# A change to a kernel

A Trainium2 kernel in raw Bass. Each change is traced through the code before it is run; then its result is given, and at the end why.

## The inputs

From the reference program:

~~~python
kernel_name = 'mk_adaln_d1_jaxref_r8_2f0ffc'
~~~

The reference program's inputs, by name, type and shape:

~~~text
L0_attn_x: float32 [4, 1024, 128]
L0_attn_Wq: float32 [128, 128]
L0_attn_Wk: float32 [32, 128]
L0_attn_Wv: float32 [32, 128]
L0_attn_Wo: float32 [128, 128]
L0_attn_q_norm_w: float32 [8]
L0_attn_k_norm_w: float32 [8]
L0_ffn_W1: float32 [8, 128, 512]
L0_ffn_b1: float32 [8, 512]
L0_ffn_W2: float32 [8, 512, 128]
L0_ffn_b2: float32 [8, 128]
L0_c: float32 [4, 128]
L0_wmod: float32 [128, 768]
~~~

## The kernel

This version passes the check below. Parts that the changes do not touch are left out, as marked.

~~~python
from contextlib import ExitStack
import numpy as np
import concourse.bass as bass
from concourse import mybir
ALU = mybir.AluOpType
ACT = mybir.ActivationFunctionType
F32 = mybir.dt.float32
BF16 = mybir.dt.bfloat16
I32 = mybir.dt.int32
AX = mybir.AxisListType
P = 128
NB, SEQ, D = 4, 1024, 128
NH, NKV, HD = 16, 4, 8
REP = NH // NKV
NQK = NH + NKV
NE, DFF = 8, 512
NC = DFF // P
QB = 512
TU = QB // P
TB = SEQ // P
NPIECE = 3
KR = NPIECE * NPIECE * HD
CAP = 30.0
SCALE = float(HD) ** -0.5
LN_EPS, RMS_EPS = 1e-5, 1e-6
QKVW = (NH + 2 * NKV) * HD
VW = 32
RING = 4
LAG = 2
KB_OF = (TU, 2 * TU)
SLOTS_OF = (NKV * KB_OF[0], NKV * KB_OF[1])
SLOTS = sum(SLOTS_OF)
assert SLOTS % RING == 0 and SLOTS_OF[0] % RING == 0
SETUP_USES = 1 + NB
PREP = ["stat", "root", "xn", "lnT", "qkv0", "qkv1", "square", "rms", "rroot", "heads", "spin_q", "spin_k",
        "qT", "qT2", "kT", "kT2"]
WITH_BANK = {"lnT", "qkv0", "qkv1", "qT", "kT", "turn", "oT", "wo", "rank", "hsT", "ffn", "w8", "b2"}
STEPS = (2 * QB + NE * (P - 1)) // P
QUARTERS = -(-STEPS // TU)
WROW = 2 * DFF + NC
WRING = 4
LEAD = 2
NOW = 7
def prep_items(back):
    return [(what, 0, back) for what in PREP]
CHAIN = ["oT", "wo", "stat2", "root2", "xn2", "pick", "pick2", "rank", "place", "steps"]
def slot_shape(qb, l):
    kv, kb = divmod(l, KB_OF[qb])
    d = kb - TU * qb
    return kv, kb, max(d, 0) * P, d >= 0
def quarter_steps(q):
    return min(TU, STEPS - TU * q)
def experts(steps, following):
    out = []
    ahead = steps + following
    for j, (u, back) in enumerate(steps):
        items = []
        if u == 0 and j == 0:
            items.append(("hsT", 0, back))
        if u == STEPS - 1 and j + 1 < len(steps):
            items.append(("hsT", 0, steps[j + 1][1]))
        if (u + 1) % TU == 0 and u + 1 < STEPS:
            items.append(("hsT", (u + 1) // TU, back))
        items.append(("ffn", u, back))
        if j + LEAD < len(ahead):
            items.append(("weights", *ahead[j + LEAD]))
        if u == STEPS - 1:
            items.append(("end", 0, back))
        out.append(items)
    return out
EARLY = [(u, 2) for u in range(NOW, STEPS)]
LATE = [(u, 2) for u in range(STEPS)] + [(u, 1) for u in range(NOW)]
LATEST = [(u, back) for back in (2, 1) for u in range(STEPS)]
FIRST = [(u, 1) for u in range(NOW)]
TAIL = [(u, 1) for u in range(STEPS)]
def shift(steps):
    return [(u, back - 1) for u, back in steps[:LEAD]]
def plan(kind, qb):
    nkb, n = KB_OF[qb], SLOTS_OF[qb]
    at = [[] for _ in range(n)]
    def put(slot, *items):
        at[min(slot, n - 1)] += items
    def along(count, first, last):
        long = [QB - slot_shape(qb, l)[2] for l in range(first, last)]
        ends = np.cumsum(long)
        return [first + int(np.searchsorted(ends, (j + 0.5) * ends[-1] / count)) for j in range(count)]
    for k in range(NKV - 1):
        put((k + 1) * nkb + LAG, ("turn", k, 0))
    if (kind, qb) == ("first", 0):
        for slot, item in zip(along(len(PREP), 0, 12), prep_items(-1)):
            put(slot, item)
        put(13, ("stacks", 0, -1), ("v", 0, -1))
        return at
    if qb == 0:
        put(0, ("stacks", 0, -1))
        put(8, ("v", 0, -1))
    elif kind != "last":
        for back, first, last in ((-1, 2, 15), (-2, 15, 30)):
            for slot, item in zip(along(len(PREP), first, last), prep_items(back)):
                put(slot, item)
        put(18, ("stacks", 0, -1))
        put(30, ("v", 0, -1))
    put(LAG, ("turn", NKV - 1, 1))
    for what, slot in zip(CHAIN, (3, 3, 4, 5, 6, 7, 7, 8, 9, 9) if qb else (3, 3, 4, 5, 6, 7, 7, 8, 9, 9)):
        put(slot, (what, 0, 1))
    for t in range(TU):
        put(10 + t, ("scatter", t, 1))
    put(14, ("sorted", 0, 1))
    if qb and kind != "first":
        for t in range(TU):
            put(t, ("gather", t, 3))
        put(2, ("w8", 0, 3))
        put(6, ("b2", 0, 3))
    following = shift(EARLY)
    if kind == "first":
        steps, first, last = FIRST, 18, n
        put(12, ("weights", 0, 1), ("weights", 1, 1))
    elif qb == 0:
        steps, first, last = EARLY, 0, n
        following = shift(LATE)
    elif kind == "mid":
        steps, first, last = LATE, 0, n
    else:
        steps, first, last = LATEST, 0, n
        following = []
    for slot, items in zip(along(len(steps), first, last), experts(steps, following)):
        put(slot, *items)
        if qb and items[-1][0] == "end" and items[-1][2] == 2:
            for t in range(TU):
                put(slot + 2 + t, ("gather", t, 2))
            put(slot + 8, ("w8", 0, 2), ("b2", 0, 2))
    return at
PLAN = {
    (kind, qb): plan(kind, qb) for kind in ("first", "mid", "last") for qb in range(2)
}
def tail():
    out = [("turn", NKV - 1, 1)]
    out += [("gather", t, 2) for t in range(TU)]
    out += [(what, 0, 1) for what in CHAIN]
    out += [("weights", u, 1) for u in range(LEAD)]
    out += [("scatter", t, 1) for t in range(TU)]
    out += [("sorted", 0, 1), ("w8", 0, 2), ("b2", 0, 2)]
    for items in experts(TAIL, []):
        out += items
    out += [("gather", t, 1) for t in range(TU)] + [("w8", 0, 1), ("b2", 0, 1)]
    return out
PLAN_TAIL = tail()
for phase_of in (("first", 1), ("mid", 1)):
    banked = [i for slot in PLAN[phase_of] for i in slot if i[0] in WITH_BANK]
    assert banked[-1] == ("ffn", NOW - 1, 1)
def uses(items):
    return sum(i[0] in WITH_BANK for i in items)
def uses_of(p):
    return sum(uses(s) for s in p)
USES_SETUP = SETUP_USES + uses(prep_items(0))
USES = {kind: uses_of(PLAN[kind, 0]) + uses_of(PLAN[kind, 1]) for kind in ("first", "mid", "last")}
assert USES["mid"] % 2 == 0
def use_base(kind, qb, i):
    if kind == "setup":
        return 0
    base = USES_SETUP + (uses_of(PLAN[kind, 0]) if qb == 1 else 0)
    if kind == "mid":
        base += USES["first"] + i * USES["mid"]
    if kind in ("last", "tail"):
        base += USES["first"] + (NB - 2) * USES["mid"] + (USES["last"] if kind == "tail" else 0)
    return base
def slot_base(b, qb):
    return b * SLOTS + qb * SLOTS_OF[0]
def diagonals(qb, l):
    return sum(slot_shape(qb, i)[3] for i in range(l))
def unit_of(b, qb, back):
    half = (qb - back) % 2
    return b - (back - qb + half) // 2, half, 2 * b + qb - back
def spread(ap, axis, n):
    shape = list(ap.shape)
    assert shape[axis] == 1
    shape[axis] = n
    return ap.broadcast_to(tuple(shape))
def wait(eng, sem, value):
    if isinstance(value, int) and value <= 0:
        return
    eng.wait_ge(sem, value)
CHAIN_LOOP = 178
def adaln_block(nc, x, wqkv, wo, q_w, k_w, weights, b2, c, wmod, rope, out, chain_counts):
    ctx = ExitStack()
    with ctx:
        def sb(name, shape, dt=F32):
            return ctx.enter_context(nc.sbuf_tensor(name, shape, dt))
        def ps(name, shape, dt=F32):
            return ctx.enter_context(nc.psum_tensor(name, shape, dt))
        def sem(name):
            return ctx.enter_context(nc.semaphore(name))
# ... lines 193 to 207 left out
        Q = [sb(f"q_stack{i}", [KR, NH, QB], BF16) for i in range(2)]
        K = [sb(f"k_stack{i}", [KR, i + 1, NKV, QB], BF16) for i in range(2)]
        V = [sb(f"v_pad{i}", [P, KB_OF[i], NKV, VW]) for i in range(2)]
# ... lines 211 to 243 left out
        near = sb("near", [P, TU, NE], I32)
        w8 = sb("w8", [P, 2, TU, NE])
        w8_t = sb("w8_t", [NE, QB])
        before2 = sb("before2", [P, P])
# ... lines 248 to 264 left out
        w_row = sb("w_row", [P, 2, QUARTERS * TU], I32)
        h_sorted = sb("h_sorted", [P, STEPS, D])
        h2_t = sb("h2_t", [P, 2, QB])
        h1 = sb("h1", [P, 2, NC, P])
# ... lines 269 to 274 left out
        q_dram = nc.dram_tensor("q_dram", (NB, 2, NPIECE, HD, NH, QB), BF16, kind="Internal").ap()
        k_dram = nc.dram_tensor("k_dram", (NB, 2, NPIECE, HD, NKV, QB), BF16, kind="Internal").ap()
        h_dram = [nc.dram_tensor(f"h_dram{i}", (STEPS * P, D), F32, kind="Internal").ap() for i in range(2)]
        y_dram = [nc.dram_tensor(f"y_dram{i}", (STEPS * P, D), F32, kind="Internal").ap() for i in range(2)]
        s_alone = sem("s_alone")
        s_small = sem("s_small")
        s_x0 = sem("s_x0")
# ... lines 282 to 319 left out
        def ds(i, n):
            return slice(i, i + n) if isinstance(i, int) else bass.ds(i, n)
        STORES = 2 * NPIECE
        LOADS = (NPIECE + 1, NPIECE + 2)
        CONSTS = 14
        block = ctx.enter_context(nc.Block())
        @block.sync
        def _(sp):
# ... lines 328 to 336 left out
            sp.dma_start(x_all[:, TU:, :], xt[:, TU:, :]).then_inc(s_x, 16)
            sp.dma_start(b2_sb[:, :], b2).then_inc(s_b2, 16)
            sp.wait_ge(s_zero, 1)
            for i in range(2):
                sp.dma_start(h_dram[i].rearrange("(s p) d -> p s d", p=P), spread(y_sb[:, 0, 0:1, :], 1, STEPS)) \
                    .then_inc(s_h_zero, 16)
            def store_pieces(b, half):
                sp.wait_ge(s_split, 2 * (2 * b + half) + 2)
                sp.sem_inc(s_alone, 1)
                for i in range(NPIECE):
                    for dst, src in ((k_dram, k_pieces), (q_dram, q_pieces)):
                        dst = dst[ds(b, 1), half, i, :, :, :].rearrange("a d h t -> h (a d) t")
                        sp.dma_start(dst, src[:, i, :]).then_inc(s_stored, 16)
            def load_stacks(b, qb):
                sp.wait_ge(s_stored, 16 * STORES * (2 * b + qb + 1))
                sp.sem_inc(s_alone, 1)
                wait(sp, s_scored, 2 * (slot_base(b, 0) if qb else slot_base(b, 0) - SLOTS_OF[1]))
                sp.sem_inc(s_alone, 1)
                for half in range(qb + 1):
                    src = k_dram[ds(b, 1), half, :, :, :, :].rearrange("a j d h t -> a (j d) (h t)")
                    sp.dma_start(K[qb][:, half, :, :], spread(src, 0, NPIECE)).then_inc(s_stack[qb], 16)
                for i in range(NPIECE):
                    src = q_dram[ds(b, 1), qb, i, :, :, :].rearrange("a d h t -> a d (h t)")
                    rows = slice(i * NPIECE * HD, (i + 1) * NPIECE * HD)
                    sp.dma_start(Q[qb][rows, :, :], spread(src, 0, NPIECE)).then_inc(s_stack[qb], 16)
            xo = out.rearrange("b (t p) d -> p (b t) d", p=P)
            def store_out(b, qb):
                sp.wait_ge(s_sum, 2 * b + qb + 2)
                sp.sem_inc(s_alone, 1)
                here = ds(b * TB + qb * TU, TU)
                sp.dma_start(xo[:, here, :], x_all[:, here, :]).then_inc(s_out, 16)
            def load_sorted(qb, unit):
                sp.wait_ge(s_scattered, 16 * 2 * TU * (unit + 1))
                sp.sem_inc(s_alone, 1)
                wait(sp, s_turned, QUARTERS * unit)
                sp.sem_inc(s_alone, 1)
                sp.dma_start(h_sorted[:, :, :], h_dram[qb].rearrange("(s p) d -> p s d", p=P)).then_inc(s_sorted, 16)
            def store_y(qb, unit, q):
                sp.wait_ge(s_y_free, QUARTERS * unit + q + 1)
                sp.sem_inc(s_alone, 1)
                if q == 0:
                    wait(sp, s_sum, unit)
                    sp.sem_inc(s_alone, 1)
                n = quarter_steps(q)
                rows = y_dram[qb][q * TU * P:(q * TU + n) * P, :]
                sp.dma_start(rows.rearrange("(s p) d -> p s d", p=P), y_sb[:, q % 2, 0:n, :]).then_inc(s_y_stored[q % 2], 16)
            def do(item, b, qb):
                kind, which, back = item
                ub, uqb, unit = unit_of(b, qb, back)
                if kind == "kT2":
                    store_pieces(ub, uqb)
                if kind == "stacks":
                    load_stacks(ub, uqb)
                if kind == "sorted":
                    load_sorted(uqb, unit)
                if kind == "ffn" and which and which % TU == 0:
                    store_y(uqb, unit, which // TU - 1)
                if kind == "end":
                    store_y(uqb, unit, QUARTERS - 1)
                if kind == "b2":
                    store_out(ub, uqb)
            def phase(b, qb, kind):
                for slot in PLAN[kind, qb]:
                    for item in slot:
                        do(item, b, qb)
            store_pieces(0, 0)
            load_stacks(0, 0)
            for qb in range(2):
                phase(0, qb, "first")
            with sp.Fori(0, NB - 2) as i:
                for qb in range(2):
# ... lines 408 to 414 left out
        def _(pool):
            own = [0]
            def done(ins):
                own[0] += 1
                ins.then_inc(s_const, 1)
# ... lines 420 to 448 left out
            def pad_values(b, qb):
                pool.wait_ge(s_roped, 2 * b + qb + 1)
                wait(pool, s_pv, slot_base(b, 0) if qb else slot_base(b, 0) - SLOTS_OF[1])
                pool.sem_inc(s_alone, 1)
                src = qkv[:, 0:KB_OF[qb], NQK * HD:].rearrange("p t (k d) -> p t k d", d=HD)
                nc.gpsimd.tensor_copy(V[qb][:, :, :, 0:HD], src).then_inc(s_v[qb], 1)
            def pool_wait(sem, value):
                wait(pool, sem, value)
                pool.sem_inc(s_alone, 1)
            def scatter(qb, unit, t):
                if t == 0:
                    pool_wait(s_xn2, unit + 1)
                    pool_wait(s_place, unit + 1)
                    pool_wait(s_sorted, 16 * unit)
                for j in range(2):
                    to = bass.IndirectOffsetOnAxis(place[:, qb, j, t:t + 1], 0)
                    nc.gpsimd.indirect_dma_start(h_dram[qb], to, xn2[:, t, :], None).then_inc(s_scattered, 16)
            def load_weights(qb, unit, u):
                pool_wait(s_w_row, unit + 1)
                had = u - WRING if u >= WRING else max(range(u, STEPS, WRING)) - STEPS
                pool_wait(s_h1_used, STEPS * unit + had + 1)
                row = bass.IndirectOffsetOnAxis(w_row[:, qb, u:u + 1], 0)
                nc.gpsimd.indirect_dma_start(w_ring[:, u % WRING, :], None, weights, row).then_inc(s_weights[u % WRING], 16)
            def gather(qb, unit, t):
                if t == 0:
                    for i in range(2):
                        pool_wait(s_y_stored[i], 16 * (QUARTERS // 2 * (unit + 1) + 1))
                    pool_wait(s_sum, unit + 1)
                for j in range(2):
                    at = bass.IndirectOffsetOnAxis(place[:, qb, j, t:t + 1], 0)
                    nc.gpsimd.indirect_dma_start(y_tok[:, j, t, :], None, y_dram[qb], at).then_inc(s_gathered, 16)
            def do(item, b, qb):
                kind, which, back = item
                ub, uqb, unit = unit_of(b, qb, back)
                if kind == "v":
                    pad_values(ub, uqb)
                if kind == "scatter":
                    scatter(uqb, unit, which)
                if kind == "weights":
                    load_weights(uqb, unit, which)
                if kind == "gather":
                    gather(uqb, unit, which)
            def phase(b, qb, items):
                for l in range(SLOTS_OF[qb]):
                    g = slot_base(b, qb) + l
                    kv, kb, off, diagonal = slot_shape(qb, l)
                    if diagonal:
                        pool.wait_ge(s_exp, g + 1)
                        pool.sem_inc(s_alone, 1)
                        tri = probs[:, l % RING, :, off:off + P]
                        nc.gpsimd.affine_select(out=tri, in_=tri, compare_op=ALU.is_ge, fill=0.0, base=0,
                                                pattern=[[0, REP], [1, P]], channel_multiplier=-1).then_inc(s_masked, 1)
                    for item in items[l]:
                        do(item, b, qb)
# ... lines 503 to 518 left out
        def _(act):
# ... lines 520 to 536 left out
            def exponential(b, qb, l):
                g = slot_base(b, qb) + l
                _, _, off, _ = slot_shape(qb, l)
                p = probs[:, l % RING, :, off:QB]
                act.wait_ge(s_tanh, 2 * g + 2)
                nc.scalar.activation(p, p, ACT.Exp, scale=CAP).then_inc(s_exp, 1)
            def phase(b, qb, last=False):
                n = SLOTS_OF[qb]
                for l in range(n):
                    if l + 1 < n:
                        cap(b, qb, l + 1)
                    elif not last:
                        cap(b + qb, 1 - qb, 0)
                    exponential(b, qb, l)
# ... lines 551 to 559 left out
        def _(pe):
            use = {}
            def begin(kind, qb=0, i=0):
                use.update(base=use_base(kind, qb, i), n=0, parity=use_base(kind, qb, 0) % 2)
            def take():
                n = use["base"] + use["n"]
                wait(pe, s_bank_free, n - 1)
                p = bank[:, (use["parity"] + use["n"]) % 2, :]
                use["n"] += 1
                return p, n
            def read_of(n):
                pe.wait_ge(s_bank_free, n + 1)
            def transposes(p, src_of, rows=P):
                for t in range(TU):
                    last = nc.tensor.transpose(p[0:rows, t * P:(t + 1) * P], src_of(t), ident[:, :])
                last.then_inc(s_bank_full, 1)
# ... lines 576 to 584 left out
            def prep(item, own_b, own_qb, marks):
# ... lines 586 to 601 left out
                if kind in ("qT", "kT"):
                    pe.wait_ge(s_roped, 2 * b + half + 1)
                    p, n = take()
                    if kind == "qT":
                        transposes(p, lambda t: rot_b[:, t, 0:NH * HD])
                    else:
                        transposes(p, lambda t: k_rot[:, t, :], rows=NKV * HD)
            def qk(b, qb, l):
                g = slot_base(b, qb) + l
                kv, kb, off, _ = slot_shape(qb, l)
                if l == 0:
                    pe.wait_ge(s_stack[qb], 16 * LOADS[qb] * (b + 1))
                for hh in range(REP):
                    if hh % 2 == 0:
                        wait(pe, s_tanh, 2 * (g - 1) + hh // 2 + 1)
                    last = nc.tensor.matmul(scores[:, hh, off:QB], K[qb][:, kb // TU, kv, kb % TU * P:(kb % TU + 1) * P],
                                            Q[qb][:, kv * REP + hh, off:QB], start=True, stop=True)
                    if hh % 2:
                        last.then_inc(s_scored, 1)
            def pv(b, qb, l):
# ... lines 622 to 627 left out
                if diagonal:
                    pe.wait_ge(s_masked, b * 2 * NKV * TU + diagonals(0, qb * SLOTS_OF[0]) + diagonals(qb, l) + 1)
                else:
                    pe.wait_ge(s_exp, g + 1)
                for hh in range(REP):
# ... lines 633 to 636 left out
            def finish(item, own_b, own_qb, marks):
                kind, which, back = item
                b, qb, unit = unit_of(own_b, own_qb, back)
                if kind == "turn":
                    k = which
# ... lines 642 to 657 left out
                if kind == "rank":
                    pe.wait_ge(s_w8, unit + 1)
                    p, n = take()
                    tokens = w8[:, qb, :, :].rearrange("p t e -> p (t e)")
                    nc.tensor.matmul(p[:, 0:TU * NE], before2[:, :], tokens, start=True, stop=True)
                    nc.tensor.matmul(p[:, TU * NE:2 * TU * NE], all2[:, :], tokens, start=True, stop=True) \
                        .then_inc(s_bank_full, 1)
                if kind == "hsT":
# ... lines 666 to 671 left out
                    marks[kind, which] = n
                if kind == "w8":
                    p, n = take()
                    transposes(p, lambda t: w8[:, qb, t, :], rows=NE)
                    marks[kind] = n
                if kind == "b2":
                    read_of(marks["w8"])
                    p, n = take()
                    for t in range(TU):
                        last = nc.tensor.matmul(p[:, t * D:(t + 1) * D], w8_t[:, t * P:(t + 1) * P], b2_sb[:, :],
                                                start=True, stop=True)
                    last.then_inc(s_bank_full, 1)
                if kind == "ffn":
                    u, q = which, which // TU
                    if u % TU == 0:
                        read_of(marks["hsT", q])
                    pe.wait_ge(s_weights[u % WRING], 16 * (len(range(u % WRING, STEPS, WRING)) * unit + u // WRING + 1))
                    p, n = take()
                    for ch in range(NC):
# ... lines 691 to 693 left out
                    if u:
                        second(u - 1, unit, marks["ffn"])
                    marks["ffn"] = n
                if kind == "end":
                    second(STEPS - 1, unit, marks["ffn"])
            def second(u, unit, n):
                read_of(n)
                if u % TU == 0:
                    wait(pe, s_y_free, QUARTERS * unit + u // TU)
                for ch in range(NC):
                    last = nc.tensor.matmul(y_ps[:, u % TU, :], h1[:, u % 2, ch, :],
                                            w_ring[:, u % WRING, DFF + ch * D:DFF + (ch + 1) * D],
                                            start=(ch == 0), stop=(ch == NC - 1))
                last.then_inc(s_h1_used, 1)
            def phase(b, qb, kind, i=0):
                begin(kind, qb, i)
                n, marks = SLOTS_OF[qb], dict(ffn=use["base"] - 1)
                items = PLAN[kind, qb]
                before = (b, 0) if qb else (b - 1, 1)
                for l in range(n):
                    if l + 1 < n:
                        qk(b, qb, l + 1)
                    elif (kind, qb) != ("last", 1):
                        qk(b + qb, 1 - qb, 0)
                    for item in items[l]:
                        if item[0] in PREP:
                            prep(item, b, qb, marks)
                        else:
                            finish(item, b, qb, marks)
                    if l >= LAG:
                        pv(b, qb, l - LAG)
                    elif (kind, qb) != ("first", 0):
                        pv(*before, SLOTS_OF[before[1]] + l - LAG)
            marks = {}
            for item in prep_items(0):
# ... lines 729 to 731 left out
            for b in range(NB):
                p, _ = take()
                nc.tensor.matmul(p[:, :], silu_bc[:, b, :], wmod_sb[:, 2 * D:], start=True, stop=True).then_inc(s_bank_full, 1)
            assert use["n"] == USES_SETUP
            qk(0, 0, 0)
            phase(0, 0, "first")
            pe.wait_ge(s_b2, 16)
            phase(0, 1, "first")
            with pe.Fori(0, NB - 2) as i:
                for qb in range(2):
                    phase(i + 1, qb, "mid", i)
            for qb in range(2):
                phase(NB - 1, qb, "last")
            for l in range(SLOTS_OF[1] - LAG, SLOTS_OF[1]):
                pv(NB - 1, 1, l)
            begin("tail")
            marks = dict(ffn=use["base"] - 1)
            for item in PLAN_TAIL:
                finish(item, NB, 0, marks)
        @block.vector
        def _(dve):
            v = nc.vector
            use, chain = {}, dict(base=0, n=0)
            def link(ins, plain=False):
                chain["n"] += 1
                ins.then_inc(s_chain, 1)
                dve.wait_ge(s_chain, chain["base"] + chain["n"])
                if plain:
                    dve.sem_inc(s_alone, 1)
            def begin(kind, qb=0, i=0):
                use.update(base=use_base(kind, qb, i), n=0, parity=use_base(kind, qb, 0) % 2)
            def full():
                dve.wait_ge(s_bank_full, use["base"] + use["n"] + 1)
                p = bank[:, (use["parity"] + use["n"]) % 2, :]
                use["n"] += 1
                return p
            def rsqrt(y, val, n):
                a, i = nw_a[:, 0:n], nw_i[:, 0:n]
                link(v.tensor_scalar(i, val.bitcast(I32), 1, None, ALU.logical_shift_right))
                link(v.tensor_scalar(y.bitcast(I32), i, -1.0, float(0x5F3759DF), ALU.mult, ALU.add))
                for _ in range(3):
                    link(v.scalar_tensor_tensor(out=a, in0=y, scalar=-0.5, in1=y, op0=ALU.mult, op1=ALU.mult))
                    link(v.tensor_tensor(a, a, val, ALU.mult))
                    link(v.scalar_tensor_tensor(out=y, in0=a, scalar=1.5, in1=y, op0=ALU.add, op1=ALU.mult))
            begin("setup")
            dve.wait_ge(s_exp0, 1)
            link(v.tensor_scalar(silu_w[:, 1, :], silu_w[:, 0, :], 1.0, None, ALU.add))
            link(v.reciprocal(silu_w[:, 1, :], silu_w[:, 1, :]))
            v.tensor_tensor(silu_w[:, 2, :], c_t[:, :], silu_w[:, 1, :], ALU.mult).then_inc(s_silu, 1)
            dve.wait_ge(s_silu, 1)
            v.tensor_copy(silu_bc[:, :, :], spread(silu_w[:, 2, :].rearrange("p (b a) -> p b a", a=1), 2, P)).then_inc(s_silu, 1)
            p = full()
            link(v.tensor_copy(mod_t[:, :, :], p[:, 0:6 * NB].rearrange("p (i b) -> p i b", b=NB)))
            for i in (1, 4):
                link(v.tensor_scalar(mod_t[:, i, :], mod_t[:, i, :], 1.0, None, ALU.add))
            v.tensor_copy(nw_a[:, 0:1], mod_t[:, 0, 0:1]).then_inc(s_bank_free, 1)
            def prep(item, own_b, own_qb):
                kind = item[0]
                b, half, _ = unit_of(own_b, own_qb, item[2])
                here = slice(half * TU, (half + 1) * TU)
                part = qkv[:, here, 0:NQK * HD]
                q_cols, k_cols, hh = slice(0, NH * HD), slice(NH * HD, NQK * HD), HD // 2
                def heads(ap):
                    return ap.rearrange("p t (h d) -> p t h d", d=HD)
                def table(f, n, count, cols=slice(0, HD)):
                    return spread(rope_w[:, f, n, here, cols].rearrange("p t (a d) -> p t a d", a=1), 2, count)
                def turned(src, n, count):
                    a, r = heads(rot_a[:, :, src]), heads(rot_b[:, :, src])
                    v.tensor_tensor(r[:, :, :, 0:hh], a[:, :, :, hh:], table(1, n, count, slice(0, hh)), ALU.mult)
                    link(v.tensor_tensor(r[:, :, :, hh:], a[:, :, :, 0:hh], table(1, n, count, slice(hh, HD)), ALU.mult))
                    link(v.tensor_tensor(a, a, table(0, n, count), ALU.mult))
                if kind == "stat":
                    for t in range(TU):
                        last = v.bn_stats(stats[:, t, :], x_all[:, ds(b * TB + half * TU + t, 1), :])
                    link(last, plain=True)
                    for t in range(TU):
                        last = v.bn_aggr(mean_var[:, t, :], stats[:, t, :])
                    link(last)
                if kind == "root":
                    link(v.tensor_scalar(var_e[:, :], mean_var[:, :, 1], LN_EPS, None, ALU.add))
                    rsqrt(rstd[:, :], var_e[:, :], TU)
                if kind == "xn":
                    for t in range(TU):
                        last = v.tensor_scalar(xn[:, t, :], x_all[:, ds(b * TB + half * TU + t, 1), :],
                                               mean_var[:, t, 0:1], rstd[:, t:t + 1], ALU.subtract, ALU.mult)
                    last.then_inc(s_xn, 1)
                if kind == "lnT":
                    v.tensor_scalar(h_t[:, :], full(), mod_t[:, 1, ds(b, 1)], mod_t[:, 0, ds(b, 1)],
                                    ALU.mult, ALU.add).then_inc(s_bank_free, 1)
                if kind in ("qkv0", "qkv1"):
                    p, t0 = full(), half * TU + 2 * (kind == "qkv1")
                    if kind == "qkv0":
                        wait(dve, s_v[1], b)
                    v.tensor_copy(qkv[:, t0:t0 + 2, :], p[:, 0:2 * QKVW].rearrange("p (t n) -> p t n", t=2)) \
                        .then_inc(s_bank_free, 1)
                    dve.wait_ge(s_bank_free, use["base"] + use["n"])
                if kind == "square":
                    link(v.tensor_tensor(rot_a[:, :, :], part, part, ALU.mult))
                if kind == "rms":
                    link(v.tensor_reduce(mean_sq[:, :], rot_a[:, :, :].rearrange("p t (h d) -> p (t h) d", d=HD),
                                         AX.X, ALU.add))
                    link(v.tensor_scalar(mean_sq[:, :], mean_sq[:, :], 1.0 / HD, RMS_EPS, ALU.mult, ALU.add))
                if kind == "rroot":
                    rsqrt(rms[:, :], mean_sq[:, :], TU * NQK)
                if kind == "heads":
                    if isinstance(b, int) and b == 0 and half == 0:
                        dve.wait_ge(s_tables, 6)
                    r = spread(rms[:, :].rearrange("p (t h a) -> p t h a", t=TU, a=1), 3, HD)
                    link(v.tensor_tensor(heads(rot_a[:, :, :]), heads(part), r, ALU.mult))
                if kind == "spin_q":
                    turned(q_cols, 0, NH)
                if kind == "spin_k":
                    turned(k_cols, 1, NKV)
                    v.tensor_tensor(rot_b[:, :, q_cols], rot_b[:, :, q_cols], rot_a[:, :, q_cols], ALU.add)
                    v.tensor_tensor(k_rot[:, :, :], rot_b[:, :, k_cols], rot_a[:, :, k_cols], ALU.add).then_inc(s_roped, 1)
                if kind in ("qT", "kT"):
                    p, pieces, rows = (full(), q_pieces, P) if kind == "qT" else (full(), k_pieces, NKV * HD)
                    if kind == "qT":
                        wait(dve, s_stored, 16 * STORES * (2 * b + half))
                    p, left = p[0:rows, :], rest[0:rows, :]
                    link(v.tensor_copy(pieces[:, 0, :], p))
                    v.tensor_tensor(left, p, pieces[:, 0, :], ALU.subtract).then_inc(s_bank_free, 1)
                    dve.wait_ge(s_bank_free, use["base"] + use["n"])
                if kind in ("qT2", "kT2"):
                    pieces, rows = (q_pieces, P) if kind == "qT2" else (k_pieces, NKV * HD)
                    left = rest[0:rows, :]
                    link(v.tensor_copy(pieces[:, 1, :], left))
                    v.tensor_tensor(pieces[:, 2, :], left, pieces[:, 1, :], ALU.subtract).then_inc(s_split, 1)
            def evacuate(b, qb, k):
                g = slot_base(b, qb) + (k + 1) * KB_OF[qb]
                dve.wait_ge(s_pv, g)
                v.tensor_copy(o_sb[:, k % 2, :], o_ps[:, :]).then_inc(s_o, 1)
            def keep_y(unit, q):
                n = quarter_steps(q)
                dve.wait_ge(s_h1_used, STEPS * unit + q * TU + n)
                dve.wait_ge(s_y_stored[q % 2], 16 * (QUARTERS // 2 * unit + q // 2 + 1))
                v.tensor_copy(y_sb[:, q % 2, 0:n, :], y_ps[:, 0:n, :]).then_inc(s_y_free, 1)
            def finish(item, own_b, own_qb):
                kind, which, back = item
                b, qb, unit = unit_of(own_b, own_qb, back)
                res = x_all[:, ds(b * TB + qb * TU, TU), :]
                if kind == "turn":
                    k, p = which, full()
                    o = p.rearrange("p (t h r) -> p t h r", t=TU, h=REP)
                    link(v.reciprocal(den[:, :, :], o[:, :, :, HD]))
                    d = spread(den[:, :, :].rearrange("p t (h a) -> p t h a", a=1), 3, HD)
                    to = o_tok[:, :, k * REP * HD:(k + 1) * REP * HD].rearrange("p t (h d) -> p t h d", d=HD)
                    v.tensor_tensor(to, o[:, :, :, 0:HD], d, ALU.mult).then_inc(s_bank_free, 1)
                if kind == "oT":
                    v.tensor_copy(o_t[:, :], full()).then_inc(s_bank_free, 1)
                if kind == "wo":
                    p = full()
                    ga = spread(gates[:, ds(b, 1), 0, :], 1, TU)
                    v.tensor_tensor(attn[:, :, :], p.rearrange("p (t d) -> p t d", t=TU), ga, ALU.mult) \
                        .then_inc(s_bank_free, 1)
                    dve.wait_ge(s_bank_free, use["base"] + use["n"])
                    link(v.tensor_tensor(res, res, attn[:, :, :], ALU.add), plain=True)
                if kind == "stat2":
                    for t in range(TU):
                        last = v.bn_stats(stats2[:, t, :], x_all[:, ds(b * TB + qb * TU + t, 1), :])
                    link(last, plain=True)
                    for t in range(TU):
                        last = v.bn_aggr(mean_var2[:, t, :], stats2[:, t, :])
                    link(last)
                if kind == "root2":
                    link(v.tensor_scalar(var_e[:, :], mean_var2[:, :, 1], LN_EPS, None, ALU.add))
                    rsqrt(rstd2[:, :], var_e[:, :], TU)
                if kind == "xn2":
                    wait(dve, s_scattered, 16 * 2 * TU * unit)
                    for t in range(TU):
                        last = v.tensor_scalar(xn2[:, t, :], x_all[:, ds(b * TB + qb * TU + t, 1), :],
                                               mean_var2[:, t, 0:1], rstd2[:, t:t + 1], ALU.subtract, ALU.mult)
                    last.then_inc(s_xn2, 1)
                    dve.wait_ge(s_xn2, unit + 1)
                s, m, r, over, sg = (pick_f[:, i, :] for i in range(5))
                if kind == "pick":
                    first2 = [spread(mod_pick[:, ds(b, 1), i, :], 1, TU) for i in (1, 0)]
                    link(v.tensor_tensor(pick[:, :, :], xn2[:, :, 0:2], first2[0], ALU.mult))
                    link(v.tensor_tensor(pick[:, :, :], pick[:, :, :], first2[1], ALU.add))
                    link(v.tensor_tensor(s, pick[:, :, 0], pick[:, :, 1], ALU.add))
                    link(v.tensor_scalar(m, s, -1.0, None, ALU.mult))
                    link(v.tensor_tensor(m, m, s, ALU.max))
                    link(v.tensor_copy(pick_i[:, 0, :], m))
                    link(v.tensor_copy(r, pick_i[:, 0, :]))
                if kind == "pick2":
                    link(v.tensor_tensor(over, r, m, ALU.is_gt))
                    link(v.tensor_tensor(r, r, over, ALU.subtract))
                    link(v.tensor_scalar(sg, s, 0.0, 2.0, ALU.is_ge, ALU.mult))
                    link(v.scalar_tensor_tensor(out=r, in0=sg, scalar=-1.0, in1=r, op0=ALU.add, op1=ALU.mult))
                    link(v.tensor_copy(pick_i[:, 0, :], r))
                    link(v.tensor_scalar(pick_i[:, 1, :], pick_i[:, 0, :], NE - 1, None, ALU.bitwise_and))
                    h = spread(pick_i[:, 1, :].rearrange("p (t a) -> p t a", a=1), 2, NE)
                    link(v.tensor_tensor(near[:, :, :], expert[:, :, :], h, ALU.subtract))
                    link(v.tensor_scalar(near[:, :, :], near[:, :, :], NE - 1, None, ALU.bitwise_and))
                    v.tensor_scalar(w8[:, qb, :, :], near[:, :, :], 1.0, 0.5, ALU.is_le, ALU.mult).then_inc(s_w8, 1)
                if kind == "rank":
                    v.tensor_copy(rank[:, :, :, :].rearrange("p i t e -> p (i t e)"), full()[:, 0:2 * TU * NE]) \
                        .then_inc(s_bank_free, 1)
                    dve.wait_ge(s_bank_free, use["base"] + use["n"])
                    for t in range(1, TU):
                        link(v.tensor_tensor(rank[:, 1, t, :], rank[:, 1, t, :], rank[:, 1, t - 1, :], ALU.add))
# ... lines 933 to 940 left out
                if kind == "place":
                    first = spread(starts[:, :].rearrange("p (a e) -> p a e", a=1), 1, TU)
                    link(v.scalar_tensor_tensor(out=rank[:, 0, :, :], in0=first, scalar=float(P), in1=rank[:, 0, :, :],
                                                op0=ALU.mult, op1=ALU.add))
                    for j in range(2):
# ... lines 946 to 950 left out
                    v.tensor_copy(place[:, qb, :, :], place_f[:, :, :]).then_inc(s_place, 1)
                if kind == "steps":
                    end = spread(ends[:, :].rearrange("p (a e) -> p a e", a=1), 1, QUARTERS * TU)
                    link(v.tensor_tensor(over_end[:, :, :], end, step_no[:, :, :], ALU.is_le))
                    link(v.tensor_reduce(of_step[:, :], over_end[:, :, :], AX.X, ALU.add))
                    link(v.tensor_scalar(of_step[:, :], of_step[:, :], float(NE - 1), float(P), ALU.min, ALU.mult))
                    v.tensor_scalar(w_row[:, qb, :], of_step[:, :], row_no[:, 0:1], None, ALU.add).then_inc(s_w_row, 1)
                if kind == "hsT":
                    q, w = which, quarter_steps(which) * P
                    p = full()
                    wait(dve, s_h1_used, STEPS * unit + ((q - 1) * TU if q >= 2 else (QUARTERS - 1) * TU - STEPS if q == 0 else 0))
                    v.tensor_scalar(h2_t[:, q % 2, 0:w], p[:, 0:w], mod_t[:, 4, ds(b, 1)], mod_t[:, 3, ds(b, 1)],
                                    ALU.mult, ALU.add).then_inc(s_bank_free, 1)
                    dve.sem_inc(s_turned, 1)
                if kind == "w8":
                    v.tensor_copy(w8_t[:, :], full()[0:NE, :]).then_inc(s_bank_free, 1)
                if kind == "b2":
                    p = full()
                    dve.wait_ge(s_gathered, 16 * 2 * TU * (unit + 1))
                    y0, y1 = y_tok[:, 0, :, :], y_tok[:, 1, :, :]
                    link(v.tensor_tensor(y0, y0, y1, ALU.add))
                    v.scalar_tensor_tensor(out=y0, in0=y0, scalar=0.5, in1=p.rearrange("p (t d) -> p t d", t=TU),
                                           op0=ALU.mult, op1=ALU.add).then_inc(s_bank_free, 1)
                    dve.wait_ge(s_bank_free, use["base"] + use["n"])
                    gb = spread(gates[:, ds(b, 1), 1, :], 1, TU)
                    link(v.tensor_tensor(y0, y0, gb, ALU.mult))
                    v.tensor_tensor(res, res, y0, ALU.add).then_inc(s_sum, 1)
                if kind == "ffn":
                    u, p = which, full()
                    if u < 2:
                        wait(dve, s_h1_used, STEPS * unit)
                    else:
                        dve.wait_ge(s_h1_used, STEPS * unit + u - 1)
                    for ch in range(NC):
                        last = v.tensor_scalar(h1[:, u % 2, ch, :], p[:, ch * P:(ch + 1) * P],
                                               w_ring[:, u % WRING, 2 * DFF + ch:2 * DFF + ch + 1], 0.0, ALU.add, ALU.max)
                    last.then_inc(s_bank_free, 1)
                    if u and u % TU == 0:
                        keep_y(unit, u // TU - 1)
                if kind == "end":
                    keep_y(unit, QUARTERS - 1)
            def phase(b, qb, kind, i=0):
                begin(kind, qb, i)
                items = PLAN[kind, qb]
                before = (b, 0) if qb else (b - 1, 1)
                nkb = KB_OF[qb]
                for l in range(SLOTS_OF[qb]):
                    for item in items[l]:
                        if item[0] in PREP:
                            prep(item, b, qb)
                        else:
                            finish(item, b, qb)
                    ended, k = (l + 1 - LAG) % nkb == 0, (l + 1 - LAG) // nkb - 1
                    if ended and k >= 0:
                        evacuate(b, qb, k)
                    elif ended and k == -1 and (kind, qb) != ("first", 0):
                        evacuate(*before, NKV - 1)
            dve.wait_ge(s_const, CONSTS)
            v.tensor_copy(step_no[:, :, :], step_i[:, :, :])
            link(v.tensor_copy(row_no[:, :], row_i[:, :]))
            dve.wait_ge(s_x0, 16)
            for item in prep_items(0):
                prep(item, 0, 0)
            for b in range(NB):
# ... lines 1015 to 1018 left out
                v.tensor_scalar(mod_pick[:, b, 1, :], p[:, 2 * D:2 * D + 2], 1.0, None, ALU.add).then_inc(s_bank_free, 1)
                dve.wait_ge(s_bank_free, use["base"] + use["n"])
            for b in range(0, NB, 2):
                g = gates[:, b:b + 2, :, :].rearrange("p b i d -> p (b i d)")
# ... lines 1023 to 1026 left out
                link(v.scalar_tensor_tensor(out=g, in0=g, scalar=-1.0, in1=size, op0=ALU.add, op1=ALU.mult))
            dve.wait_ge(s_x, 16)
            phase(0, 0, "first")
            dve.wait_ge(s_h_zero, 32)
            phase(0, 1, "first")
            before_loop = chain["n"]
            with dve.Fori(0, NB - 2) as i:
                chain.update(base=before_loop + i * CHAIN_LOOP, n=0)
                for qb in range(2):
                    phase(i + 1, qb, "mid", i)
                chain_counts["loop"] = chain["n"]
            chain.update(base=before_loop + (NB - 2) * CHAIN_LOOP, n=0)
# ... lines 1039 to 1044 left out
def rope_tables():
    inv = (np.float32(1.0) / np.float32(10000.0) ** (np.arange(0, HD, 2, dtype=np.float32) / np.float32(HD))).astype(np.float32)
    angle = np.outer(np.arange(SEQ, dtype=np.float32), inv).astype(np.float32)
    angle = np.concatenate([angle, angle], axis=-1)
    sign = np.where(np.arange(HD) < HD // 2, -1.0, 1.0).astype(np.float32)
    return np.stack([np.cos(angle), np.sin(angle) * sign]).astype(np.float32)
def kernel(**inputs):
    import concourse.bacc as bacc
    from concourse.bass_utils import run_bass_kernel_spmd
    nc = bacc.Bacc("TRN2", target_bir_lowering=False, num_devices=1)
    given = {n.removeprefix("L0_"): np.asarray(a) for n, a in inputs.items()}
    arrays = {
        "x": given["attn_x"],
# ... lines 1058 to 1060 left out
        "k_w": given["attn_k_norm_w"],
        "weights": np.concatenate([
            given["ffn_W1"],
            given["ffn_W2"].reshape(NE, NC, P, D).transpose(0, 2, 1, 3).reshape(NE, P, NC * D),
            given["ffn_b1"].reshape(NE, NC, P).transpose(0, 2, 1)], axis=2).reshape(NE * P, WROW),
        "b2": given["ffn_b2"],
        "c": given["c"].T,
        "wmod": given["wmod"],
        "rope": rope_tables(),
    }
    arrays = {f"in_{n}": np.ascontiguousarray(a) for n, a in arrays.items()}
    args = [nc.dram_tensor(n, a.shape, mybir.dt.from_np(a.dtype), kind="ExternalInput").ap() for n, a in arrays.items()]
    args.append(nc.dram_tensor("out", (NB, SEQ, D), F32, kind="ExternalOutput").ap())
    counts = {}
    adaln_block(nc, *args, counts)
    assert counts["loop"] == CHAIN_LOOP, counts
    r = run_bass_kernel_spmd(nc, [arrays], core_ids=[0])
    return r.results[0]["out"]
~~~

## The check

Each version is built for the chip and then run in the instruction-level simulator with its race detector on. The run must end, and the outputs must be finite and agree with the reference within bounds. A version can fail by a data race, a semaphore race, a deadlock, NaN or inf, wrong values, a read of memory that it has not written, or a refusal by the build. The simulator fills memory that was never written with NaN and refuses most reads of bytes that still belong to an earlier tile. The race detector takes semaphore waits and drains, with what follows from them, as order. Queue order serves between TensorE's matmuls and transposes, except in the row-tile case below; on another engine it does not order a compute instruction's write after an earlier compute instruction's read, whatever the distance. It also counts as data races, when nothing orders them, two engines on one PSUM bank and 32-partition quadrant, reads included; two matmuls from different row tiles of one tiling mode into one bank and quadrant; and two Pool instructions in which different Q7 cores both read or both write the same 16 partitions, the cores being counted from each operand's start partition. A wait on an engine's compute instruction covers its earlier compute instructions. Most reads of SBUF or PSUM bytes last written under another tensor's name are refused, padding included.

## Change 1, to the kernel above

~~~diff
--- before.py
+++ after.py
@@ -26,7 +26,7 @@
 QKVW = (NH + 2 * NKV) * HD
 VW = 32
 RING = 4
-LAG = 2
+LAG = 1
 KB_OF = (TU, 2 * TU)
 SLOTS_OF = (NKV * KB_OF[0], NKV * KB_OF[1])
 SLOTS = sum(SLOTS_OF)
@@ -40,7 +40,7 @@
 WROW = 2 * DFF + NC
 WRING = 4
 LEAD = 2
-NOW = 7
+NOW, NEXT = 5, 13
 def prep_items(back):
     return [(what, 0, back) for what in PREP]
 CHAIN = ["oT", "wo", "stat2", "root2", "xn2", "pick", "pick2", "rank", "place", "steps"]
@@ -68,9 +68,10 @@
             items.append(("end", 0, back))
         out.append(items)
     return out
-EARLY = [(u, 2) for u in range(NOW, STEPS)]
-LATE = [(u, 2) for u in range(STEPS)] + [(u, 1) for u in range(NOW)]
-LATEST = [(u, back) for back in (2, 1) for u in range(STEPS)]
+EARLY = [(u, 2) for u in range(NOW, NEXT)]
+LATE = [(u, 3) for u in range(NEXT, STEPS)] + [(u, 2) for u in range(STEPS)] \
+    + [(u, 1) for u in range(NOW)]
+LATEST = LATE[:-NOW] + [(u, 1) for u in range(STEPS)]
 FIRST = [(u, 1) for u in range(NOW)]
 TAIL = [(u, 1) for u in range(STEPS)]
 def shift(steps):
@@ -101,20 +102,19 @@
         put(18, ("stacks", 0, -1))
         put(30, ("v", 0, -1))
     put(LAG, ("turn", NKV - 1, 1))
-    for what, slot in zip(CHAIN, (3, 3, 4, 5, 6, 7, 7, 8, 9, 9) if qb else (3, 3, 4, 5, 6, 7, 7, 8, 9, 9)):
+    if qb:
+        slots, scatters = (3, 4, 5, 6, 7, 9, 10, 11, 13, 13), 14
+    else:
+        slots, scatters = (3, 3, 4, 5, 5, 6, 6, 7, 8, 8), 8
+    for what, slot in zip(CHAIN, slots):
         put(slot, (what, 0, 1))
     for t in range(TU):
-        put(10 + t, ("scatter", t, 1))
-    put(14, ("sorted", 0, 1))
-    if qb and kind != "first":
-        for t in range(TU):
-            put(t, ("gather", t, 3))
-        put(2, ("w8", 0, 3))
-        put(6, ("b2", 0, 3))
+        put(scatters + t, ("scatter", t, 1))
+    put(scatters + TU, ("sorted", 0, 1))
     following = shift(EARLY)
     if kind == "first":
-        steps, first, last = FIRST, 18, n
-        put(12, ("weights", 0, 1), ("weights", 1, 1))
+        steps, first, last = FIRST, 22, n
+        put(16, ("weights", 0, 1), ("weights", 1, 1))
     elif qb == 0:
         steps, first, last = EARLY, 0, n
         following = shift(LATE)
@@ -125,10 +125,12 @@
         following = []
     for slot, items in zip(along(len(steps), first, last), experts(steps, following)):
         put(slot, *items)
-        if qb and items[-1][0] == "end" and items[-1][2] == 2:
+        if items[-1][0] == "end" and items[-1][2] > 1:
+            back = items[-1][2]
             for t in range(TU):
-                put(slot + 2 + t, ("gather", t, 2))
-            put(slot + 8, ("w8", 0, 2), ("b2", 0, 2))
+                put(slot + 2 + t, ("gather", t, back))
+            put(slot + 1, ("w8", 0, back))
+            put(slot + 6, ("b2", 0, back))
     return at
 PLAN = {
     (kind, qb): plan(kind, qb) for kind in ("first", "mid", "last") for qb in range(2)
@@ -145,9 +147,9 @@
     out += [("gather", t, 1) for t in range(TU)] + [("w8", 0, 1), ("b2", 0, 1)]
     return out
 PLAN_TAIL = tail()
-for phase_of in (("first", 1), ("mid", 1)):
+for phase_of, u in ((("first", 1), (NOW - 1, 1)), (("mid", 0), (NEXT - 1, 2)), (("mid", 1), (NOW - 1, 1))):
     banked = [i for slot in PLAN[phase_of] for i in slot if i[0] in WITH_BANK]
-    assert banked[-1] == ("ffn", NOW - 1, 1)
+    assert banked[-1] == ("ffn", *u)
 def uses(items):
     return sum(i[0] in WITH_BANK for i in items)
 def uses_of(p):
@@ -801,6 +803,7 @@
                     link(v.tensor_tensor(r[:, :, :, hh:], a[:, :, :, 0:hh], table(1, n, count, slice(hh, HD)), ALU.mult))
                     link(v.tensor_tensor(a, a, table(0, n, count), ALU.mult))
                 if kind == "stat":
+                    dve.sem_inc(s_alone, 1)
                     for t in range(TU):
                         last = v.bn_stats(stats[:, t, :], x_all[:, ds(b * TB + half * TU + t, 1), :])
                     link(last, plain=True)
@@ -887,6 +890,7 @@
                     dve.wait_ge(s_bank_free, use["base"] + use["n"])
                     link(v.tensor_tensor(res, res, attn[:, :, :], ALU.add), plain=True)
                 if kind == "stat2":
+                    dve.sem_inc(s_alone, 1)
                     for t in range(TU):
                         last = v.bn_stats(stats2[:, t, :], x_all[:, ds(b * TB + qb * TU + t, 1), :])
                     link(last, plain=True)
~~~

### Trace

1. Hunks in order.
- `LAG = 1`: pv, the evacuations, and the turn slots.
- `NOW, NEXT = 5, 13`, with `EARLY`, `LATE` and `LATEST` rewritten: the split of the 15 expert steps over phases (h2_t, h1, w_ring, y_ps, s_h1_used, s_weights).
- CHAIN slots, scatter slots and the `sorted` slot: place, w8, w_row, xn2, h_dram, h_sorted, s_scattered, s_sorted.
- The fixed back-3 gather/w8/b2 goes. These items now follow each `end` with back above 1 (y_tok, w8_t, s_gathered, s_sum).
- First-phase experts start at slot 22, their weights at 16.
- Plan asserts are extended.
- Two `dve.sem_inc(s_alone, 1)` before bn_stats.

2. Constants. STEPS = 2040 // 128 = 15, QUARTERS = 4, SLOTS_OF = (16, 32). EARLY is u = 5..12 (8 steps). LATE is 2 + 15 + 5 = 22 steps. LATEST is `LATE[:-NOW]` (17) plus 15, so 32 steps. One qb=1 kv run is 5·512 + 384 + 256 + 128 = 3328 columns, 13312 in all.

3. Do the build asserts hold? Mid 0 puts EARLY at slots 0, 2, ..., 14, so ffn 12 is at 14 and nothing banked follows. Mid 1 puts ffn 4 at 21.5·13312/22 = 13009, slot 30, while kT is at 28 and b2 at 29. First 1 also puts ffn 4 at slot 30. Bank uses per mid iteration are 10 prep, 8 turn, 6 chain, 8 hsT, 30 ffn and 4 w8/b2, which is 66 and even. Each item still runs once per iteration, so the printed changes leave the chain count of 178 alone. The asserts hold.

4. LAG = 1. Evacuation k falls at slot (k+1)·nkb and its turn one slot later, the same spacing as before. Could turn 3 at slot 1 of first/1 overwrite `den` while turn 2 still reads it, now that no prep precedes it? The evacuation for k = 3 is issued later on DVE than turn 2 and increments s_o. The turn on PE consumes o_sb and so depends on that increment (its wait is among the lines left out). DVE then waits through `full()`. A wait on the evacuation covers the earlier turn, so the order exists.

5. Phase boundaries. ffn 13 opens qb=1 with `marks = dict(ffn=use["base"] - 1)`, and the last bank use of mid 0 is ffn 12, as asserted. second(12) waits for y_free 4·unit + 3, given by keep_y(2) at DVE's ffn 12. ffn 5 after ffn 4 works likewise. `marks["hsT", q]` is read only at u = 0, 4, 8, 12, each with its hsT in the same phase.

6. Buffers kept longer. w8 half 0 of unit 2b−2 is read at slot 2 of qb=1 and rewritten by pick2 at slot 10. place half 0 is gathered in slots 3 to 6, b2 at slot 7 waits for s_gathered, and the rewrite is at 13. w_row half 0 is last needed for the weights of u = 14, consumed by ffn 14 at slot 1, before `steps` at 13. These close.

7. h_sorted is one buffer. `load_sorted` waits for s_scattered of its unit and `wait(sp, s_turned, QUARTERS * unit)`.
- qb=0: sorted at 8 + 4 = 12. hsT 3 of the earlier unit is also at slot 12. SP waits there for DVE's slot 12, and nothing DVE needs by then is behind SP's wait.
- Mid qb=1: sorted at slot 18. hsT 3 back 2 has j = 13: 13.5·605.1 = 8169, slot 18. hsT 0 back 1 rides on u = 14 back 2, j = 16: 16.5/22·13312 = 9984, slot 23. That is after 18, so it is fed.
- First qb=1: sorted at 18, first expert at 22 or later.

8. Last qb=1: same sorted slot, but LATEST has 32 steps. u = 14 back 2 is again j = 16, now at 16.5/32·13312 = 6864. Slot 15 ends at 6656 and slot 16 at 7168, so it sits at slot 16. `experts` gives there, in order: `("hsT", 0, 1)`, `("ffn", 14, 2)`, weights (1,1), `("end", 0, 2)`. hsT 0 back 1 transposes unit 6 (b = 3), whose `("sorted", 0, 1)` is at slot 18. Is the load still reachable from SP?

SP walks the plan in order. At slot 16 it meets `end` back 2: `store_y(uqb, unit, QUARTERS - 1)`, with unit 5, executes `sp.wait_ge(s_y_free, QUARTERS * unit + q + 1)`, i.e. 24. The 24th increment comes from DVE's `keep_y(unit, QUARTERS - 1)` in its own `end` item, which follows hsT 0 back 1 in DVE's program. DVE's hsT stops at `full()` until PE's transposes of unit 6 increment s_bank_full. Those need h_sorted of unit 6, which SP loads only at slot 18, behind the blocked store_y. PE's hsT lines are partly left out, but h_sorted is filled only by that DMA, so PE must wait for s_sorted.

The cycle is: SP store_y(5, 3) → DVE end → DVE hsT 0 of unit 6 → PE hsT → SP load_sorted(unit 6) → after store_y on the same queue.

9. A second loop confirms it. Pool at slot 16 has weights (1,1): `had` = 13 − 15 = −2, so it waits for s_h1_used 15·6 − 1 = 89, meaning second(13) of unit 5. PE issues that inside ffn 14, after the hsT 0 it is stuck on. Scatter t = 3 is at Pool slot 17, behind that wait, so s_scattered never reaches its 16·8·7 either. Two independent edges block the load.

10. Was the earlier layout different here? There LATEST had 30 steps and hsT 0 back 1 at 14.5/30·13312 = 6434, slot 14, with sorted at slot 14 put before the experts and scatters at 10 to 13. The load preceded its reader in program order. The change moved sorted to 18 and the reader only to 16.

11. Remaining places. The added sem_inc lines sit before bn_stats with no wait on s_alone in the printed lines. The gathers back 3 at slots 3 to 6 wait for stores of the `end` at slot 1, which SP reaches. Scatter at qb=0 slot 8 needs `place`, on DVE in slot 8; DVE reaches it without any Pool work from after that scatter.

12. Weighing. The asserts pass and the mid loop is fed. No ordering fault was found earlier in the run. In the last batch's second phase, SP, DVE, PE and Pool are expected to stop at slot 16 on every schedule, since only in-order queues and the waits are involved. The forecast is a deadlock.

Verdict before the run: it deadlocks (chance of passing: 4 in 100).

### Result

The version deadlocked.

~~~text
DeadlockException: Deadlock detected!
simulate(): machine quiescent with 8 timeline(s) still parked — deadlock:
  Core 0: DVE waits for PE, PE waits for SP, SP waits for DVE.
  The program has branches, so an instruction said to be still to come may never run.
  Core 0: DVE is stuck at I-9998 (EventSemaphore, just before kernel.py:966): s_bank_full (Sem112) is 218 and must be >= 219. PE I-6590 (Matmult, kernel.py:672) would add 1, but comes 4 instructions after I-6586, where PE is stuck; 50 more instructions would add to it.
  Core 0: PE is stuck at I-6586 (EventSemaphore, just before kernel.py:672): s_sorted (Sem134) is 112 and must be >= 128. SP I-422 (DMACopy, kernel.py:375) would add 16, but comes 4 instructions after I-416, where SP is stuck; 1 more instruction would add to it.
  Core 0: SP is stuck at I-416 (EventSemaphore, just before kernel.py:384): s_y_free (Sem141) is 23 and must be >= 24. DVE I-10009 (TensorCopy, kernel.py:871) would add 1, but comes 9 instructions after I-9998, where DVE is stuck; 8 more instructions would add to it.
  Core 0: PL is stuck at I-1617 (EventSemaphore, just before kernel.py:473): s_h1_used (Sem140) is 88 and must be >= 89. PE I-6601 (Matmult, kernel.py:706) would add 1, but comes 13 instructions after I-6586, where PE is stuck; 31 more instructions would add to it.
  Core 0: ACT is stuck at I-3164 (Activation, kernel.py:533): s_scored (Sem121) is 356 and must be >= 357. PE I-6614 (Matmult, kernel.py:619) would add 1, but comes 23
~~~

## Trying a fix

Steps 8 and 9 found it: DVE at s_bank_full 218/219 is hsT 0 of unit 6, PE at s_sorted 112/128 awaits its load, SP at s_y_free 23/24 is store_y(5, 3), and Pool at s_h1_used 88/89 is weights (1, 1). The last second phase needs its earlier chain, scatters and load back.

~~~diff
--- before.py
+++ after.py
@@ -103,5 +103,5 @@
         put(30, ("v", 0, -1))
     put(LAG, ("turn", NKV - 1, 1))
-    if qb:
+    if qb and kind != "last":
         slots, scatters = (3, 4, 5, 6, 7, 9, 10, 11, 13, 13), 14
     else:
~~~

The last second phase now scatters at slots 8 to 11 and loads at 12, before hsT 0 of unit 6 at 16. hsT 3 of unit 5 falls at slot 12 and needs nothing behind SP's load. The back-3 gathers and b2 end at slot 7, before place is rewritten at 8; w8 is read at 2, rewritten at 6. Bank counts stay. The main risk is the tail, which has not yet run under LAG = 1. Chance of passing: 85 in 100.

The patched version passed the check.

The run confirms that the wait cycle is gone and that the last phase and the tail end cleanly; the patched version was not run on a chip. The patch cures the fault and gives up the later chain, scatters and load in the last second phase. "needs its earlier chain, scatters and load back" is inexact: `scatters` was 10 before the change and is now 8, the first-half layout. No other printed phase needs mending.

## Why change 1 failed

The rule comes from the code and its waits: each queue executes its plan in slot order, so a load must not stand behind a wait that can be met only after its own reader has run. Before the change the load came ahead of the expert items of its slot. A chip would hang too (not run): the waits are real, and the Trainium skill's page on debugging hangs names unsatisfiable semaphore waits as a cause.

The trace in hindsight. Step 8 decided it, with slot 16 for the reader against 18 for the load. Steps 8 and 9 hold.

Step 8 rested on the left-out hsT lines of PE, and said so; the message confirms the s_sorted wait. Step 4 rested on the left-out turn lines. The first result settles that the run gets through the mid loop, as steps 3 to 7 found, since the stall is at unit 5's last y_free. Step 9's second edge goes with the same repair: in the patched version scatter t = 3 is at slot 11, ahead of the weights at slot 16.

To carry over. When a static plan moves a load or lengthens the list that spreads its consumers, recompute for every phase kind, the last included, the slot of the load and of its first reader, and check what stands before the load on its own queue and before the scatters that feed it on theirs.
